# A change to a kernel

A Trainium2 kernel in raw Bass for eight cores. Each change is traced through the code before it is run; then its result is given, and at the end why.

## The inputs

From the reference program:

~~~python
kernel_name = 'mk_cond_seq_d4_seqx_r4_31fcd0'
~~~

The reference program's inputs, by name, type and shape, before any split over the cores:

~~~text
x: float32 [16, 256, 256]
cond_2048: float32 [16, 512]
mask_BxSx1_fk1: float32 [16, 256, 1]
mask_BxS_ff1: float32 [16, 256]
mask_BxS_ik0: int32 [16, 256]
L0_cond_ln_w: float32 [256]
L0_cond_ln_b: float32 [256]
L0_cond_Wq: float32 [256, 256]
L0_cond_bq: float32 [256]
L0_cond_Wk: float32 [256, 256]
L0_cond_bk: float32 [256]
L0_cond_Wv: float32 [256, 256]
L0_cond_bv: float32 [256]
L0_cond_W_emb: float32 [512, 512]
L0_cond_b_emb: float32 [512]
L0_cond_ln2_w: float32 [256]
L0_cond_ln2_b: float32 [256]
L0_cond_W_out: float32 [256, 256]
L0_cond_b_out: float32 [256]
L1_cond_norm_w: float32 [256]
L1_cond_norm_b: float32 [256]
L1_cond_q_w: float32 [256, 256]
L1_cond_q_b: float32 [256]
L1_cond_k_w: float32 [256, 256]
L1_cond_k_b: float32 [256]
L1_cond_v_w: float32 [256, 256]
L1_cond_v_b: float32 [256]
L1_cond_emb_w: float32 [512, 512]
L1_cond_emb_b: float32 [512]
L1_cond_sb_norm_w: float32 [256]
L1_cond_sb_norm_b: float32 [256]
L1_cond_out_w: float32 [256, 256]
L1_cond_out_b: float32 [256]
L2_cond_norm_scale: float32 [256]
L2_cond_norm_bias: float32 [256]
L2_cond_Wq: float32 [256, 256]
L2_cond_bq: float32 [256]
L2_cond_Wk: float32 [256, 256]
L2_cond_bk: float32 [256]
L2_cond_Wv: float32 [256, 256]
L2_cond_bv: float32 [256]
L2_cond_film_emb_W: float32 [512, 512]
L2_cond_film_emb_b: float32 [512]
L2_cond_film_norm_scale: float32 [256]
L2_cond_film_norm_bias: float32 [256]
L2_cond_film_out_W: float32 [256, 256]
L2_cond_film_out_b: float32 [256]
L3_cond_ln_g: float32 [256]
L3_cond_ln_b: float32 [256]
L3_cond_ada_w: float32 [768, 512]
L3_cond_ada_b: float32 [768]
L3_cond_in_proj_w: float32 [1024, 256]
L3_cond_conv_w: float32 [512, 4]
L3_cond_conv_b: float32 [512]
L3_cond_x_proj_w: float32 [96, 512]
L3_cond_dt_proj_w: float32 [512, 64]
L3_cond_dt_proj_b: float32 [512]
L3_cond_A_log: float32 [512, 16]
L3_cond_D_param: float32 [512]
L3_cond_out_proj_w: float32 [256, 512]
~~~

## The kernel

This version passes the check below. Parts that the changes do not touch are left out, as marked.

~~~python
from contextlib import ExitStack
import numpy as np
import concourse.bass as bass
from concourse import mybir
F32 = mybir.dt.float32
BF16 = mybir.dt.bfloat16
I32 = mybir.dt.int32
ALU = mybir.AluOpType
ACT = mybir.ActivationFunctionType
AX = mybir.AxisListType
P = 128
CORES = 8
B, T, D = 2, 256, 256
E = 512
TT = T // P
FT = D // P
KE = E // P
BT = B * T
EPS = 1e-5
LANES = range(B)
LINEAR_STEP = {0: 0, 2: 1}
HEADS = (8, 16, 16)
DI, N, RANK, TAPS = 2 * D, 16, 64, 4
MT = DI // P
XR = RANK + 2 * N
BC = slice(RANK, XR)
QUARTER = 32
BLOCKS = BT // P
SH = HEADS[1]
DH = D // SH
HG = 4
GROUPS_OF_HEADS = SH // HG
HEAD_ROWS = P // HG
MAX_ROW, MASK_ROW = DH, DH + 1
PADDED = GROUPS_OF_HEADS * P
VW = 32
VECTORS = tuple((f"{n}{l}", FT) for l in range(3) for n in ("ln_w", "ln_b")) \
# ... lines 38 to 41 left out
VECTOR_COLUMNS = sum(w for _, w in VECTORS)
ROWS = {0: ("bq", "bv", "b_out"), 1: ("bv", "b_out"), 2: ("bq", "bv", "b_out")}
class Signal:
    def __init__(self, sem, per=1):
        self.sem, self.per = sem, per
    def nth(self, step, n):
        return step * self.per + n
def wait(eng, signal, step, n=1):
    eng.wait_ge(signal.sem, signal.nth(step, n))
def k_tiles(dram):
    return dram.rearrange("(k p) n -> p k n", p=P)
def columns_of(vectors):
    at, views = 0, {}
    for name, width in VECTORS:
        views[name] = vectors[:, at:at + width]
        at += width
    return views
def stay_warm(pe, spare, ident, n):
    for _ in range(n):
        pe.matmul(spare[:, 0:P], ident[:], ident[:], start=True, stop=True)
class Persistent:
    def __init__(self, nc, ctx):
        def sb(name, shape, dt=F32):
            return ctx.enter_context(nc.sbuf_tensor(name, shape, dt))
# ... lines 66 to 83 left out
        self.mamba_w_in = ctx.enter_context(nc.semaphore("mamba_w_in"))
        self.stored = ctx.enter_context(nc.semaphore("stored"))
def attention_layers(nc, a, keep):
    used = []
    with ExitStack() as ctx:
        def sb(name, shape, dt=F32):
            return ctx.enter_context(nc.sbuf_tensor(name, shape, dt))
        def lanes(name, shape, dt=F32):
            return [sb(f"{name}_{p}", shape, dt) for p in LANES]
        def sem(name):
            used.append(nc.alloc_semaphore(name=name))
            return used[-1]
        def signals(name, per=1):
            return [Signal(sem(f"{name}_{p}"), per) for p in LANES]
        x, ident, col = keep.x, keep.ident, keep.col
        w = [sb("w0", [P, FT, 4, D]), None, sb("w2", [P, FT, 4, D])]
        Q, K, V, OUT = range(4)
# ... lines 101 to 104 left out
        keep2_raw = sb("keep2_raw", [P, B * TT], I32)
        keep2 = sb("keep2", [P, B * TT])
# ... lines 107 to 136 left out
        k_pad = lanes("k_pad", [P, GROUPS_OF_HEADS, T])
        q_pad = lanes("q_pad", [P, GROUPS_OF_HEADS, T])
# ... lines 139 to 143 left out
        probs = [t[:, at:at + HG * T].rearrange("p (h s t) -> p h s t", h=HG // 2, s=TT)
                 for t, at in ((flat[0], HG * T), (flat[1], HG * T), (flat[2], 0), (flat[2], HG * T))]
        y_heads = [flat[p][:, 0:HG * T].rearrange("p (g t) -> p g t", t=T) for p in LANES]
        y_rsum = lanes("y_rsum", [P, TT * SH])
        bank_a = [ctx.enter_context(nc.psum_tensor(f"bank_a_{p}", [P, 1024], F32)) for p in LANES]
        bank_b = [ctx.enter_context(nc.psum_tensor(f"bank_b_{p}", [P, 1024], F32)) for p in LANES]
        banks = [bank_a, bank_b]
        def upper(bank):
            return bank[:, 512:1024]
        emb_bank = [upper(bank) for bank in (bank_b[1], bank_a[0], bank_b[1], bank_a[0])]
        emb_ps = [upper(bank)[:, 0:2 * FT * B].rearrange("p (m b) -> p m b", b=B)
                  for bank in (bank_b[1], bank_b[1], bank_a[0], bank_b[1])]
        gate_bank = upper(bank_a[1])
        gate_ps = upper(bank_b[0]).rearrange("p (b d) -> p b d", b=B)
        key_slot, query_slot = [bank_a[p] for p in LANES], [bank_b[p] for p in LANES]
        value_slot = [bank_a[1], upper(bank_a[1])]
        raw_ring = [(bank_a[0], bank_b[0]), (bank_a[1], bank_b[1], bank_a[0])]
        score_ring = (bank_b[0], bank_a[0], bank_a[1])
        max_slot = [bank_b[0], bank_b[1]]
        head_slot, turn_slot = bank_b[1], [bank_a[0], bank_b[1]]
        def by_feat(bank):
            return bank[:, 0:FT * T].rearrange("p (f t) -> p f t", f=FT)
        def by_row(bank):
            return bank[:, 0:TT * D].rearrange("p (t f) -> p t f", t=TT)
        def by_group(bank):
            return bank[:].rearrange("p (g t) -> p g t", g=GROUPS_OF_HEADS)
        def by_pair(bank):
            return bank[:].rearrange("p (h s t) -> p h s t", h=HG // 2, s=TT)
        h_turn = [[by_feat(bank_a[1]), by_feat(upper(bank_a[1]))] if l == 1 else [by_feat(bank_a[p]) for p in LANES]
                  for l in range(3)]
        h_out = [[by_row(bank_b[0]), by_row(upper(bank_b[0]))] if l == 1 else [by_row(bank_b[p]) for p in LANES]
                 for l in range(3)]
        def by_head(rows_tile, heads):
            return rows_tile.rearrange("p t (h e) -> p (t h) e", h=heads)
        def x_lane(p):
            return x[:, p * TT:(p + 1) * TT, :]
        x_in = [sem(f"x_in{p}") for p in LANES]
        vec_in, cond_in, mask_in = sem("vec_in"), sem("cond_in"), [sem(f"mask_in{l}") for l in range(3)]
        w_in = [sem(f"w_in{l}") for l in range(3)]
        w0_in = [sem("w0_qk_in"), sem("w0_vo_in")]
        emb_in = [sem(f"emb_in{l}") for l in range(4)]
        gate_b_in = sem("gate_b_in")
        made, ident_made, filled, keep_made = sem("made"), sem("ident_made"), sem("filled"), sem("keep_made")
        eps_added = [sem(f"eps_added_{p}") for p in LANES]
        cond_ready, emb_rowed, emb_copied, emb_done, mod_step = (
            sem(n) for n in ("cond_ready", "emb_rowed", "emb_copied", "emb_done", "mod_step"))
        pad_made = signals("pad_made")
        gate_done, gate_ready, rate_step = (sem(n) for n in ("gate_done", "gate_ready", "rate_step"))
        N_FILLS = 3 * B
# ... lines 193 to 208 left out
        key_done, key_ready, query_done, query_ready = (
            signals(n) for n in ("key_done", "key_ready", "query_done", "query_ready"))
        raw_done, max_ready = signals("raw_done"), signals("max_ready")
        max_turned, query_shifted = signals("max_turned"), signals("query_shifted")
        scores_done, exp_ready, pv_done = signals("scores_done"), signals("exp_ready"), signals("pv_done")
        yh_ready, yh_turned, y_inverted = signals("yh_ready"), signals("yh_turned"), signals("y_inverted")
        def turn_rows(pe, target, source, done):
            for f in range(FT):
                for t in range(TT):
                    last = pe.transpose(target[:, f, t * P:(t + 1) * P], source[:, t, f * P:(f + 1) * P], ident[:])
            last.then_inc(done.sem, 1)
        def project_rows(pe, target, source, weight, done):
            for t in range(TT):
                for k in range(FT):
                    last = pe.matmul(target[:, t, :], source[:, k, t * P:(t + 1) * P], weight[:, k, :],
                                     start=(k == 0), stop=(k == FT - 1))
            last.then_inc(done.sem, 1)
        def project_feats(pe, bank, source, weight, done):
            for m in range(FT):
                for k in range(FT):
                    last = pe.matmul(by_feat(bank)[:, m, :], weight[:, k, m * P:(m + 1) * P], source[:, k, :],
                                     start=(k == 0), stop=(k == FT - 1))
            last.then_inc(done.sem, 1)
        MOD_STEPS = 5
        def embed_rows(pe, l):
            pe.wait_ge(cond_ready, 1)
            pe.wait_ge(emb_in[l], 16)
            for k in range(KE):
                last = pe.matmul(emb_bank[l][k * HEAD_ROWS:(k + 1) * HEAD_ROWS, :], cond_wide[:, k, :],
                                 emb_w[l][:, k, 0:2 * D], start=True, stop=True)
            if l == 3:
                for k in range(KE):
                    last = pe.matmul(gate_bank[k * HEAD_ROWS:(k + 1) * HEAD_ROWS, 0:D], cond_wide[:, k, :],
                                     emb_w[l][:, k, 2 * D:3 * D], start=True, stop=True)
            last.then_inc(emb_rowed, 1)
        def embed_columns(pe, l):
            pe.wait_ge(emb_copied, l + 1)
            for m in range(2 * FT):
                last = pe.matmul(emb_ps[l][:, m, :], emb_rows[l][:, m * P:(m + 1) * P], pick[:], start=True, stop=True)
            last.then_inc(emb_done, 1)
        def embed_gate(pe):
            for b in LANES:
                last = pe.matmul(gate_ps[:, b, :], pick_wide[:, b, :], emb_rows[3][:, 2 * D:3 * D], start=True, stop=True)
            last.then_inc(gate_done, 1)
        def tensor_begin(pe, l):
            for p in LANES:
                wait(pe, x_normed[p], l)
                turn_rows(pe, by_feat(bank_a[p]), rows[p], x_turned[p])
        def turn_normed_y(pe, l, p):
            wait(pe, y_normed[p], l)
            turn_rows(pe, h_turn[l][p], rows[p], h_turned[p])
        def project_h(pe, l, p):
            wait(pe, h_ready[p], l)
            project_rows(pe, h_out[l][p], feats[p], w_vo[:, :, 1, :] if l == 1 else w[l][:, :, OUT, :], out_done[p])
        def tensor_end(pe, l):
            for p in LANES:
                turn_normed_y(pe, l, p)
            if l == 0:
                stay_warm(pe, upper(bank_a[1]), ident, 4)
            for p in LANES:
                project_h(pe, l, p)
        def tensor_linear(pe, l):
# ... lines 271 to 278 left out
            else:
                pe.wait_ge(mod_step, 3 * MOD_STEPS)
            for p in LANES:
                project_rows(pe, by_row(upper(bank_a[p])), feats[p], w[l][:, :, V, :], v_done[p])
# ... lines 283 to 318 left out
        PAIRS_OF_HEADS = SH // 2
        def project_padded(pe, p, target, n, done, halves):
            for g in range(2 * halves[0], 2 * halves[-1] + 2):
                for k in range(FT):
                    last = pe.matmul(by_group(target[p])[:, g, :], w_pad[:, k, 1 - n, g * P:(g + 1) * P], feats[p][:, k, :],
                                     start=(k == 0), stop=(k == FT - 1))
                if g % 2 == 1:
                    last.then_inc(done[p].sem, 1)
        def head_rows(tile, j, g):
            return tile[j * HEAD_ROWS:(j + 1) * HEAD_ROWS, g, :]
        def scores(pe, slots, left, right, g, done):
            for half in range(TT):
                for j in range(HG):
                    last = pe.matmul(by_pair(slots[j // 2])[:, j % 2, half, :],
                                     head_rows(left, j, g)[:, half * P:(half + 1) * P], head_rows(right, j, g),
                                     start=True, stop=True)
            last.then_inc(done.sem, 1)
        def raw_slot(p, u):
            return raw_ring[p][u % len(raw_ring[p])]
        def raw_scores(pe, p, g):
            free = 2 * g + 2 - len(raw_ring[p])
            if free > 0:
                wait(pe, max_ready[p], 0, free)
            scores(pe, [raw_slot(p, 2 * g + i) for i in range(2)], q_pad[p], k_pad[p], g, raw_done[p])
        def score_unit(p, u):
            return p * PAIRS_OF_HEADS + u
        def key_scores(pe, p, g):
            n = score_unit(p, 2 * g)
            free = n + 2 - len(score_ring)
            if free > PAIRS_OF_HEADS:
                wait(pe, exp_ready[1], 0, free - PAIRS_OF_HEADS)
            elif free > 0:
                wait(pe, exp_ready[0], 0, free)
            scores(pe, [score_ring[(n + i) % len(score_ring)] for i in range(2)], k_pad[p], q_pad[p], g, scores_done[p])
        def turn_max(pe, p):
            wait(pe, max_ready[p], 0, PAIRS_OF_HEADS)
            for g in range(GROUPS_OF_HEADS):
                for half in range(TT):
                    last = pe.transpose(by_group(max_slot[p])[:, g, half * P:(half + 1) * P], negmax[p][:, half, g, :], ident[:])
            last.then_inc(max_turned[p].sem, 1)
        def weigh_values(pe, p, g):
            wait(pe, exp_ready[p], 0, 2 * g + 2)
            for half in range(TT):
                for j in range(HG):
                    last = pe.matmul(by_group(head_slot)[j * VW:(j + 1) * VW, g, :], v_heads[p][:, half, g * HG + j, :],
                                     probs[score_unit(p, 2 * g + j // 2) % len(probs)][:, j % 2, half, :],
                                     start=(half == 0), stop=(half == TT - 1))
            last.then_inc(pv_done[p].sem, 1)
        def turn_heads(pe, p):
            wait(pe, yh_ready[p], 0)
            for t in range(TT):
                for g in range(SH // HG):
                    last = pe.transpose(turn_slot[p][:, (t * 4 + g) * P:(t * 4 + g + 1) * P],
                                        y_heads[p][:, g, t * P:(t + 1) * P], ident[:])
            last.then_inc(yh_turned[p].sem, 1)
        def tensor_softmax(pe):
            l = 1
            wait(pe, feats_ready[0], l)
            project_padded(pe, 0, key_slot, 0, key_done, (0, 1))
            project_padded(pe, 0, query_slot, 1, query_done, (0, 1))
            wait(pe, feats_ready[1], l)
            project_padded(pe, 1, key_slot, 0, key_done, (0,))
            wait(pe, key_ready[0], 0, GROUPS_OF_HEADS)
            wait(pe, query_ready[0], 0, GROUPS_OF_HEADS)
            raw_scores(pe, 0, 0)
            project_padded(pe, 1, key_slot, 0, key_done, (1,))
            pe.wait_ge(mod_step, 2 * MOD_STEPS)
            project_padded(pe, 1, query_slot, 1, query_done, (0,))
            raw_scores(pe, 0, 1)
            project_padded(pe, 1, query_slot, 1, query_done, (1,))
            raw_scores(pe, 0, 2)
            wait(pe, key_ready[1], 0, GROUPS_OF_HEADS)
            for p in LANES:
                project_rows(pe, by_row(value_slot[p]), feats[p], w_vo[:, :, 0, :], v_done[p])
                if p == 0:
                    raw_scores(pe, 0, 3)
            wait(pe, query_ready[1], 0, GROUPS_OF_HEADS)
            for p in LANES:
                wait(pe, v_ready[p], l)
            raw_scores(pe, 1, 0)
            turn_max(pe, 0)
            for g in range(1, GROUPS_OF_HEADS):
                raw_scores(pe, 1, g)
            wait(pe, query_shifted[0], 0)
            wait(pe, max_ready[1], 0, PAIRS_OF_HEADS - 2)
            key_scores(pe, 0, 0)
            turn_max(pe, 1)
            for p in LANES:
                for g in range(GROUPS_OF_HEADS):
                    if g + 1 < GROUPS_OF_HEADS:
                        key_scores(pe, p, g + 1)
                    elif p == 0:
                        key_scores(pe, 1, 0)
                    if g == 0:
                        if p == 0:
                            wait(pe, query_shifted[1], 0)
                        else:
                            wait(pe, yh_ready[0], 0)
                    if p == 1 and g + 1 == GROUPS_OF_HEADS:
                        turn_heads(pe, 0)
                    weigh_values(pe, p, g)
            turn_heads(pe, 1)
            for p in LANES:
                turn_normed_y(pe, l, p)
                project_h(pe, l, p)
            embed_rows(pe, 2)
            embed_columns(pe, 2)
        def scalar_begin(act, l):
            for p in LANES:
                wait(act, x_turned[p], l)
                for f in range(FT):
                    last = act.activation(feats[p][:, f, :], by_feat(bank_a[p])[:, f, :], ACT.Identity,
                                          bias=col[f"ln_b{l}"][:, f:f + 1], scale=col[f"ln_w{l}"][:, f:f + 1])
                last.then_inc(feats_ready[p].sem, 1)
        def scalar_end(act, l):
            act.wait_ge(mod_step, MOD_STEPS * (l + 1))
            for p in LANES:
                wait(act, h_turned[p], l)
                for f in range(FT):
                    last = act.activation(feats[p][:, f, :], h_turn[l][p][:, f, :], ACT.Silu,
                                          bias=keep.mod_shift[l][:, f, p:p + 1], scale=keep.mod_scale[l][:, f, p:p + 1])
                last.then_inc(h_ready[p].sem, 1)
        def scalar_linear(act, l):
# ... lines 442 to 452 left out
            for p in LANES:
                wait(act, k_turned[p], i)
                act.activation(k_rows[p][:], by_row(bank_b[p]), ACT.Copy).then_inc(k_ready[p].sem, 1)
            wait(act, q_shifted[1], i)
            act.activation(q_rows[1][:], q_rows[1][:], ACT.Exp).then_inc(q_exp[1].sem, 1)
            for p in LANES:
                wait(act, q_turned[p], i)
                act.activation(q_feats[p][:], by_feat(upper(bank_b[p])), ACT.Copy).then_inc(q_ready[p].sem, 1)
        def copy_rows(act, l):
            act.wait_ge(emb_rowed, l + 1)
            last = act.activation(emb_rows[l][:, 0:2 * D], emb_bank[l], ACT.Copy)
            if l == 3:
                last = act.activation(emb_rows[l][:, 2 * D:3 * D], gate_bank[:, 0:D], ACT.Copy)
            last.then_inc(emb_copied, 1)
        def scalar_softmax(act):
            for p in LANES:
                for g in range(GROUPS_OF_HEADS):
                    wait(act, query_done[p], 0, g // 2 + 1)
                    act.activation(q_pad[p][:, g, :], by_group(query_slot[p])[:, g, :], ACT.Identity,
                                   bias=col["bq1"][:, g:g + 1]).then_inc(query_ready[p].sem, 1)
            act.activation(warm[:], keep.eps[:], ACT.Exp)
            for p in LANES:
                for u in range(PAIRS_OF_HEADS):
                    n = score_unit(p, u)
                    wait(act, scores_done[p], 0, u // 2 + 1)
                    if n >= PAIRS_OF_HEADS + len(probs):
                        wait(act, pv_done[1], 0, (u - len(probs)) // 2 + 1)
                    elif n >= len(probs):
                        wait(act, pv_done[0], 0, (n - len(probs)) // 2 + 1)
                    act.activation(probs[n % len(probs)], by_pair(score_ring[n % len(score_ring)]), ACT.Exp)\
                       .then_inc(exp_ready[p].sem, 1)
            act.activation(warm[:], keep.eps[:], ACT.Silu)
        def modulate(dve, l):
            shift, scale = (slice(0, FT), slice(FT, 2 * FT)) if l == 3 else (slice(FT, 2 * FT), slice(0, FT))
            n = MOD_STEPS * l
            dve.wait_ge(emb_done, l + 1)
            dve.tensor_tensor(emb[l][:], emb_ps[l], col[f"emb_b{l}"].unsqueeze(2).broadcast_to([P, 2 * FT, B]), ALU.add)\
               .then_inc(mod_step, 1)
            dve.wait_ge(mod_step, n + 1)
            dve.tensor_scalar(gain[l][:], emb[l][:, scale, :], 1.0, None, ALU.add).then_inc(mod_step, 1)
            dve.wait_ge(mod_step, n + 2)
            dve.tensor_tensor(keep.mod_scale[l][:], gain[l][:], col[f"mod_w{l}"].unsqueeze(2).broadcast_to([P, FT, B]),
                              ALU.mult).then_inc(mod_step, 1)
            dve.tensor_tensor(gain[l][:], gain[l][:], col[f"mod_b{l}"].unsqueeze(2).broadcast_to([P, FT, B]), ALU.mult)\
               .then_inc(mod_step, 1)
            dve.wait_ge(mod_step, n + 4)
            dve.tensor_tensor(keep.mod_shift[l][:], gain[l][:], emb[l][:, shift, :], ALU.add).then_inc(mod_step, 1)
        def row_stats(dve, p, source, done):
            for t in range(TT):
                dve.bn_stats(stats[p][:, t, :], source[:, t, :])
            dve.drain()
            for t in range(TT):
                last = dve.bn_aggr(mean_var[p][:, t, :], stats[p][:, t, :])
            last.then_inc(done.sem, 1)
        def row_norm(dve, p, l, source, rstd_done, done):
            wait(dve, rstd_done, l)
            for t in range(TT):
                last = dve.tensor_scalar(rows[p][:, t, :], source[:, t, :], mean_var[p][:, t, 0:1], rstd[p][:, t:t + 1],
                                         ALU.subtract, ALU.mult)
            last.then_inc(done.sem, 1)
        def gpsimd_bias(pool, l):
            for p in LANES:
                if l == 1 and p == 0:
                    wait(pool, key_ready[0], 0, 1)
                elif l == 2 and p == 0:
                    wait(pool, k_biased[0], 1)
                if l > 0:
                    wait(pool, v_ready[p], l - 1)
                pool.tensor_tensor(v_bias[p][:], row[l]["bv"].unsqueeze(1).broadcast_to([P, TT, D]),
                                   keep_row[l][:, p * TT:(p + 1) * TT].unsqueeze(2).broadcast_to([P, TT, D]), ALU.mult)\
                    .then_inc(bias_kept[p].sem, 1)
        def gpsimd_rstd(pool, l, after):
            for p in LANES:
                if after == "x":
                    row_rstd(pool, p, l, x_stats[p], x_rstd[p], 2 * l + 1)
                else:
                    row_rstd(pool, p, l, y_stats[p], y_rstd[p], 2 * l + 2)
        def row_rstd(pool, p, l, stats_done, done, nth):
            wait(pool, stats_done, l)
            pool.tensor_tensor(rstd[p][:], mean_var[p][:, :, 1], keep.eps[:], ALU.add).then_inc(eps_added[p], 1)
            pool.wait_ge(eps_added[p], nth)
            pool.tensor_tensor(rstd[p][:], rstd[p][:], keep.minus_half[:], ALU.pow).then_inc(done.sem, 1)
        def x_norms(dve, l):
            for p in LANES:
                row_norm(dve, p, l, x_lane(p), x_rstd[p], x_normed[p])
        def add_bias(dve, l):
            for p in LANES:
                dve.tensor_tensor(x_lane(p), x_lane(p), row[l]["b_out"].unsqueeze(1).broadcast_to([P, TT, D]), ALU.add)\
                   .then_inc(bias_added[p].sem, 1)
        def add_x(dve, l, p):
            wait(dve, out_done[p], l)
            wait(dve, bias_added[p], l)
            dve.tensor_tensor(x_lane(p), h_out[l][p], x_lane(p), ALU.add).then_inc(x_ready[p].sem, 1)
            if l < 2:
                wait(dve, x_ready[p], l)
                row_stats(dve, p, x_lane(p), x_stats[p])
        def vector_begin(dve):
            for p in LANES:
                dve.wait_ge(x_in[p], 16)
                row_stats(dve, p, x_lane(p), x_stats[p])
            x_norms(dve, 0)
        def vector_end(dve, l):
            if l == 1:
                for p in LANES:
                    copy_heads(dve, p)
                    divide_heads(dve, p)
                    wait(dve, y_ready[p], l)
                    row_stats(dve, p, y[p], y_stats[p])
                    row_norm(dve, p, l, y[p], y_rstd[p], y_normed[p])
            else:
                for p in LANES:
                    wait(dve, y_ready[p], l)
                    row_stats(dve, p, y[p], y_stats[p])
                for p in LANES:
                    row_norm(dve, p, l, y[p], y_rstd[p], y_normed[p])
            if l == 0:
                modulate(dve, 0)
            if l == 2:
                modulate(dve, 3)
                dve.wait_ge(gate_done, 1)
                dve.wait_ge(gate_b_in, 16)
                dve.tensor_tensor(keep.gate[:], gate_ps, gate_b[:].unsqueeze(1).broadcast_to([P, B, D]), ALU.add)\
                   .then_inc(gate_ready, 1)
            if l != 1:
                add_bias(dve, l)
            add_x(dve, l, 0)
            add_x(dve, l, 1)
            if l < 2:
                x_norms(dve, l + 1)
        def vector_linear(dve, l):
            i, v_first, heads = LINEAR_STEP[l], l == 2, HEADS[l]
            dh = D // heads
            n_q = TT * heads
            if l == 2:
                modulate(dve, 2)
            dve.wait_ge(mask_in[l], 16)
            for p in LANES:
                if l == 0:
                    dve.tensor_scalar(mask_bias[p][:], key_mask[l][:, p, :], 1.0, 1e6, ALU.subtract, ALU.mult)\
                       .then_inc(mask_made[p].sem, 1)
                else:
                    dve.tensor_scalar(mask_bias[p][:], key_mask[l][:, p, :], 1.0, -1e30, ALU.is_equal, ALU.mult)\
                       .then_inc(mask_made[p].sem, 1)
            for p in LANES:
                wait(dve, k_done[p], i)
                wait(dve, mask_made[p], i)
                for f in range(FT):
                    last = dve.scalar_tensor_tensor(k_feats[p][:, f, :], by_feat(bank_b[p])[:, f, :],
                                                    col[f"bk{l}"][:, f:f + 1], mask_bias[p][:], ALU.add, ALU.add)
                last.then_inc(k_biased[p].sem, 1)
# ... lines 603 to 655 left out
        def pad_key_mask(dve):
            dve.wait_ge(mask_in[1], 16 * B)
            for p in LANES:
                dve.tensor_scalar(mask_pad[p][:], mask_pad[p][:], 1.0, 1e6, ALU.subtract, ALU.mult).then_inc(pad_made[p].sem, 1)
        def vector_softmax(dve):
            l = 1
            def keys(p):
                wait(dve, pad_made[p], 0)
                for g in range(GROUPS_OF_HEADS):
                    wait(dve, key_done[p], 0, g // 2 + 1)
                    dve.scalar_tensor_tensor(k_pad[p][:, g, :], by_group(key_slot[p])[:, g, :], col["bk1"][:, g:g + 1],
                                             mask_pad[p][:], ALU.add, ALU.add).then_inc(key_ready[p].sem, 1)
            def maxima(p, g):
                wait(dve, raw_done[p], 0, g + 1)
                spots = negmax[p][:, :, g, :].rearrange("p s (j c) -> p j s c", c=HEAD_ROWS)[:, :, :, MAX_ROW]
                for i in range(2):
                    dve.tensor_reduce(spots[:, 2 * i:2 * i + 2, :], by_pair(raw_slot(p, 2 * g + i)), AX.X, ALU.max, negate=True)\
                       .then_inc(max_ready[p].sem, 1)
            def values(p):
                wait(dve, v_done[p], l)
                wait(dve, bias_kept[p], l)
                for t in range(TT):
                    last = dve.scalar_tensor_tensor(v_heads[p][:, t, :, 0:DH], by_row(value_slot[p])[:, t, :].rearrange("p (h e) -> p h e", e=DH),
                                                    keep_row[l][:, p * TT + t:p * TT + t + 1],
                                                    v_bias[p][:, t, :].rearrange("p (h e) -> p h e", e=DH), ALU.mult, ALU.add)
                last.then_inc(v_ready[p].sem, 1)
            def shift_query(p):
                wait(dve, max_turned[p], 0)
                dve.tensor_tensor(q_pad[p][:], by_group(max_slot[p]), q_pad[p][:], ALU.add).then_inc(query_shifted[p].sem, 1)
            modulate(dve, 1)
            add_bias(dve, l)
            keys(0)
            maxima(0, 0)
            keys(1)
            maxima(0, 1)
            maxima(0, 2)
            values(0)
            maxima(0, 3)
            values(1)
            maxima(1, 0)
            shift_query(0)
            for g in range(1, GROUPS_OF_HEADS):
                maxima(1, g)
            shift_query(1)
        def copy_heads(dve, p):
            wait(dve, pv_done[p], 0, GROUPS_OF_HEADS)
            dve.tensor_copy(y_heads[p], by_group(head_slot)).then_inc(yh_ready[p].sem, 1)
        def divide_heads(dve, p):
            wait(dve, yh_turned[p], 0)
            got = turn_slot[p][:].rearrange("p (n e) -> p n e", e=VW)
            dve.reciprocal(y_rsum[p][:], got[:, :, DH:DH + 1].rearrange("p n e -> p (n e)")).then_inc(y_inverted[p].sem, 1)
            wait(dve, y_inverted[p], 0)
            dve.tensor_tensor(by_head(y[p][:], SH), got[:, :, 0:DH], y_rsum[p][:].unsqueeze(2)
                              .broadcast_to([P, TT * SH, DH]), ALU.mult).then_inc(y_ready[p].sem, 1)
        with nc.Block() as block:
            @block.sync
            def _(sp):
# ... lines 713 to 722 left out
                for p in LANES:
                    sp.dma_start(mask_pad[p][:], a["mask"][1][p]).then_inc(mask_in[1], 16)
                for l in (1, 2, 3):
                    sp.dma_start(emb_w[l][:], k_tiles(a["emb_w"][l])).then_inc(emb_in[l], 16)
# ... lines 727 to 732 left out
                sp.dma_start(row_store[2][:], a["rows"][2].partition_broadcast(P)).then_inc(w_in[2], 16)
                sp.dma_start(key_mask[2][:], a["mask"][2].partition_broadcast(P)).then_inc(mask_in[2], 16)
                sp.dma_start(keep2_raw[:], a["keep2"]).then_inc(mask_in[2], 16)
            @block.gpsimd
            def _(pool):
                n = [0]
                def make(ins):
                    n[0] += 1
                    ins.then_inc(made, 1)
                    pool.wait_ge(made, n[0])
# ... lines 743 to 767 left out
                for p in LANES:
                    for part, value in ((negmax[p][:], 0.0), (v_heads[p][:, :, :, DH + 1:VW], 0.0),
                                        (v_heads[p][:, :, :, DH:DH + 1], 1.0)):
                        pool.memset(part, value).then_inc(filled, 1)
                gpsimd_rstd(pool, 0, "y")
                gpsimd_rstd(pool, 1, "x")
                pool.wait_ge(w_in[1], 16 * 3)
                gpsimd_bias(pool, 1)
                for mask, width in ((keep.row_mask4, QUARTER), (keep.row_mask2, 2 * QUARTER)):
                    make(pool.memset(mask[:], 0.0))
                    for first in range(0, P, width):
                        make(pool.affine_select(out=mask[:], in_=mask[:], compare_op=ALU.not_equal, fill=1.0,
                                                base=-first, pattern=[[-1, width]], channel_multiplier=1))
                pool.wait_ge(vec_in, 16)
                pool.wait_ge(ident_made, 1)
                make(pool.tensor_tensor(keep.skip[:], ident[:].unsqueeze(1).broadcast_to([P, MT, P]),
                                        col["d"].unsqueeze(2).broadcast_to([P, MT, P]), ALU.mult))
                gpsimd_rstd(pool, 1, "y")
                pool.wait_ge(keep_made, 1)
                pool.wait_ge(w_in[2], 16 * 2)
                gpsimd_rstd(pool, 2, "x")
                gpsimd_bias(pool, 2)
                gpsimd_rstd(pool, 2, "y")
            @block.tensor
            def _(pe):
                pe.wait_ge(ident_made, 1)
                stay_warm(pe, upper(bank_b[0]), ident, 12)
                tensor_begin(pe, 0)
                pe.wait_ge(w0_in[0], 16)
                tensor_linear(pe, 0)
                tensor_end(pe, 0)
                pe.wait_ge(mod_step, MOD_STEPS)
                embed_rows(pe, 1)
                stay_warm(pe, bank_a[1], ident, 8)
                embed_columns(pe, 1)
                tensor_begin(pe, 1)
# ... lines 804 to 810 left out
            def _(act):
                act.dma_start(keep.vectors[:], a["vectors"]).then_inc(vec_in, 16)
                act.dma_start(row_store[0][:], a["rows"][0].partition_broadcast(P)).then_inc(w_in[0], 16)
                act.dma_start(key_mask[0][:], a["mask"][0].partition_broadcast(P)).then_inc(mask_in[0], 16)
                act.wait_ge(vec_in, 16)
                scalar_begin(act, 0)
# ... lines 817 to 832 left out
            def _(dve):
                vector_begin(dve)
                dve.wait_ge(vec_in, 16)
                dve.wait_ge(w_in[0], 16)
                dve.wait_ge(rate_step, 1)
                dve.tensor_scalar(keep.decay_rate[:], keep.decay_rate[:], -1.0, None, ALU.mult).then_inc(rate_step, 1)
                dve.wait_ge(made, 15)
                vector_linear(dve, 0)
                vector_end(dve, 0)
                pad_key_mask(dve)
                dve.wait_ge(w_in[1], 16 * 3)
                dve.wait_ge(mask_in[2], 16 * 2)
                dve.tensor_scalar(keep2[:], keep2_raw[:], 1.0, None, ALU.not_equal).then_inc(keep_made, 1)
                dve.wait_ge(filled, KE + N_FILLS)
                vector_softmax(dve)
                vector_end(dve, 1)
                dve.wait_ge(w_in[2], 16 * 2)
                vector_linear(dve, 2)
                vector_end(dve, 2)
                for p in LANES:
                    wait(dve, x_ready[p], 2)
    nc.all_engine_barrier()
    nc.clear_and_free_semaphores(used)
    nc.all_engine_barrier()
GROUPS = ((0, 4), (4, 2), (6, 4), (10, 2), (12, 4))
FOURS, TWOS = (0, 2, 4), (1, 3)
PAIRS = N // 2
LAG = 2
TAIL = 4
def mamba(nc, a, keep, out):
    l = 3
    ND, NH, NS = 4, 3, 3
    WHOLE_PAIRS = MT * PAIRS - TAIL // 2
    WHOLE = MT * N - TAIL
    with ExitStack() as ctx:
        def sb(name, shape, dt=F32):
            return ctx.enter_context(nc.sbuf_tensor(name, shape, dt))
        def ps(name, shape):
            return ctx.enter_context(nc.psum_tensor(name, shape, F32))
        def sem(name):
            return ctx.enter_context(nc.semaphore(name))
# ... lines 874 to 899 left out
        def bank(i):
            return fours[:, i * BT:(i + 1) * BT] if i < 4 else twos[:, (i - 4) * BT:(i - 3) * BT]
# ... lines 902 to 926 left out
        def dt_bank(m):
            return bank(4) if m == 0 else front[:]
        def by_element(view):
            return view.rearrange("p (b t) -> p b t", b=B)
        def block_columns(view, k):
            return view.rearrange("p (t k) -> p t k", k=BLOCKS)[:, :, k]
        def inflow_view(i, n):
            first, count = GROUPS[i]
            tile = fours if count == 4 else twos
            return tile[:].rearrange("p (t j) -> p t j", j=count)[:, :, n - first]
        def group_of(n):
            return max(i for i, (first, _) in enumerate(GROUPS) if first <= n)
        def spread_b(eng, i):
            first, count = GROUPS[i]
            if count == 4:
                view = spread[i][:].rearrange("p k (t j) -> p k t j", j=4)
                mask, shape = keep.row_mask4, [P, BLOCKS, QUARTER, 4]
            else:
                view = spread[i][:].rearrange("p k (t j) -> p k t j", j=2)
                mask, shape = keep.row_mask2, [P, BLOCKS, 2 * QUARTER, 2]
            eng.tensor_tensor(view, b_t[:, :, first:first + count].unsqueeze(2).broadcast_to(shape),
                              mask[:].unsqueeze(1).unsqueeze(3).broadcast_to(shape), ALU.mult)\
               .then_inc(spread_ready[i], 1)
        def make_dtu(eng, m):
            eng.wait_ge(dt_ready, m + 1)
            eng.wait_ge(u_ready, m + 1)
            eng.tensor_tensor(dtu[:], dt[m % 2][:], u_act[:, m, :], ALU.mult).then_inc(dtu_ready, 1)
        PART_ORDER = [(b, q) for b in LANES for q in range(WHOLE_PAIRS, MT * PAIRS)]
        def lane_columns(b):
            return slice(b * T, (b + 1) * T)
        def see_part(eng, b, q):
            j, at = q - (MT - 1) * PAIRS, lane_columns(b)
            return eng.tensor_tensor(seen[q % NS][:, :, at], state[q % NH][:, :, at], c_rep[:, 2 * j:2 * j + 2, at], ALU.mult)
        with nc.Block() as block:
            @block.sync
            def _(sp):
                sp.wait_ge(bc_copied, 1)
                sp.dma_start(a["c_dram"], bc_rows[RANK + N:XR, :]).then_inc(c_out, 16)
                sp.wait_ge(c_out, 16)
                for j in range(N // 2):
                    sp.dma_start(c_rep[:, 2 * j:2 * j + 2, :], a["c_dram"][2 * j:2 * j + 2].partition_broadcast(P))\
                      .then_inc(c_in[j], 16)
                for b in LANES:
                    sp.wait_ge(out_ready, b + 1)
                    sp.dma_start(out[b].rearrange("(t p) d -> p t d", p=P), out_rows[:, b * TT:(b + 1) * TT, :])\
                      .then_inc(keep.stored, 16)
                sp.wait_ge(keep.stored, 16 * B)
# ... lines 974 to 1011 left out
                def project_in(out_tile, e, done):
                    for k in range(FT):
                        last = pe.matmul(out_tile, keep.in_w[:, k, e * P:(e + 1) * P], feats[:, k, :],
                                         start=(k == 0), stop=(k == FT - 1))
                    last.then_inc(done, 1)
                def project_dbl(m):
                    pe.wait_ge(u_ready, m + 1)
                    pe.matmul(dbl_bank[0:XR, :], keep.x_w[:, m, :], u_act[:, m, :], start=(m == 0), stop=(m == MT - 1))\
                      .then_inc(dbl_done, 1)
                def project_dt(m):
                    if m >= 3:
                        pe.wait_ge(y_ready, m - 2)
                    pe.matmul(dt_bank(m), keep.dt_w[:, m * P:(m + 1) * P], dt_rows[:], start=True, stop=True)\
                      .then_inc(dt_done, 1)
                def turn_b():
                    for k in range(BLOCKS):
                        last = pe.transpose(b_bank[:, k, :], block_columns(bc_rows[RANK:RANK + N, :], k),
                                            ident[RANK:RANK + N, RANK:RANK + N])
                    last.then_inc(b_turned, 1)
                def turn_dtu(m):
                    pe.wait_ge(dtu_ready, m + 1)
                    for k in range(BLOCKS):
                        last = pe.transpose(front[:, k * P:(k + 1) * P], block_columns(dtu[:], k), ident[:])
                    last.then_inc(dtu_turned, 1)
# ... lines 1036 to 1051 left out
                def add_y(q):
                    m, j = divmod(q, PAIRS)
                    pe.wait_ge(seen_ready, q + 1)
                    if j == 0 and m > 0:
                        pe.wait_ge(y_copied, m)
                    for i in range(2):
                        for k in range(BLOCKS):
                            last = pe.matmul(y_bank[:, k, :], seen[q % NS][:, i, k * P:(k + 1) * P], ident[:], is_transpose=True,
                                             start=(j == 0 and i == 0 and k == 0), stop=(k == BLOCKS - 1),
                                             skip_group_check=True)
                    last.then_inc(y_added, 1)
                def turn_y(m):
                    pe.wait_ge(dtu_t_ready, min(m + 3, MT))
                    if m >= 2:
                        pe.wait_ge(y_ready, m)
                    pe.matmul(front[:], keep.skip[:, m, :], u_act[:, m, :], start=True, stop=False, skip_group_check=True)
                    pe.wait_ge(y_copied, m + 1)
                    for k in range(BLOCKS):
                        last = pe.matmul(front[:, k * P:(k + 1) * P], y_rows[:, k, :], ident[:], is_transpose=True,
                                         start=False, stop=(k == BLOCKS - 1), skip_group_check=True)
                    last.then_inc(y_summed, 1)
                def turn_y_last(b):
                    m, target = MT - 1, lane_bank[b]
                    if b == 0:
                        pe.wait_ge(y_ready, m)
                    else:
                        pe.wait_ge(y_copied, MT)
                    pe.matmul(target, keep.skip[:, m, :], u_act[:, m, lane_columns(b)], start=True, stop=False,
                              skip_group_check=True)
                    pe.wait_ge(y_copied, MT)
                    for k in range(TT):
                        pe.matmul(target[:, k * P:(k + 1) * P], y_rows[:, b * TT + k, :], ident[:], is_transpose=True,
                                  start=False, stop=False, skip_group_check=True)
                def project_out(b, m):
                    for t in range(TT):
                        last = pe.matmul(out_bank[b][:, t, :], y_gated[:, m, b * T + t * P:b * T + (t + 1) * P],
                                         keep.gated_out_w[:, b, m, :], start=(m == 0 and t == 0),
                                         stop=(m == MT - 1 and t == TT - 1), skip_group_check=True)
                    if m == MT - 1:
                        last.then_inc(out_done, 1)
# ... lines 1092 to 1163 left out
            def _(act):
# ... lines 1165 to 1177 left out
                def copy_dtu(m):
                    act.wait_ge(dtu_turned, m + 1)
                    act.activation(dtu_t[m % 2][:].rearrange("p k d -> p (k d)"), front[:], ACT.Copy).then_inc(dtu_t_ready, 1)
                def copy_y(m):
                    act.wait_ge(y_added, min(PAIRS * (m + 1), WHOLE_PAIRS))
                    act.activation(y_rows[:], y_bank[:], ACT.Copy).then_inc(y_copied, 1)
                for b in LANES:
                    act.wait_ge(x_turned, b + 1)
# ... lines 1186 to 1193 left out
                def make_u(m):
                    act.wait_ge(conv_ready, m + 1)
                    act.activation(u_act[:, m, :], u_act[:, m, :], ACT.Silu).then_inc(u_ready, 1)
                def make_z(m):
                    act.wait_ge(z_done, m + 1)
                    act.activation(z_act[:, m, :], z_bank[m], ACT.Silu).then_inc(z_ready, 1)
# ... lines 1200 to 1205 left out
                act.wait_ge(dbl_done, MT)
                act.activation(dt_rows[:], dbl_bank[0:RANK, :], ACT.Copy).then_inc(dbl_ready, 1)
                act.wait_ge(b_turned, 1)
                act.activation(b_t[:], b_bank, ACT.Copy).then_inc(b_ready, 1)
                for part in range(3):
                    soften(0, part)
# ... lines 1212 to 1233 left out
            def _(dve):
# ... lines 1235 to 1263 left out
                def make_relu(m):
                    dve.wait_ge(soft_step, 1)
                    dve.tensor_scalar(dt_bank(m), dt_bank(m), col["dt_b"][:, m:m + 1], 0.0, ALU.add, ALU.max)\
                       .then_inc(relu_ready, 1)
                def make_dt(m):
                    dve.wait_ge(soft_step, 3 * m + 3)
                    dve.wait_ge(relu_ready, m + 1)
                    dve.tensor_tensor(dt[m % 2][:], dt_bank(m), soft[:], ALU.add).then_inc(dt_ready, 1)
                def scan(m, n):
                    s, i = m * N + n, group_of(n)
                    if n == GROUPS[i][0]:
                        dve.wait_ge(inflow_done, m * len(GROUPS) + i + 1)
                    dve.wait_ge(decay_ready, s + 1)
                    if n % 2 == 0 and s // 2 >= NH:
                        dve.wait_ge(seen_ready, s // 2 - NH + 1)
                    dve.tensor_tensor_scan(state[s // 2 % NH][:, n % 2, :], decay[s % ND][:], inflow_view(i, n), 0.0,
                                           ALU.mult, ALU.add).then_inc(state_ready, 1)
                def scan_part(b, n):
                    s, i, at = (MT - 1) * N + n, group_of(n), lane_columns(b)
                    if b == 0:
                        if n == GROUPS[i][0]:
                            dve.wait_ge(inflow_done, MT * len(GROUPS))
                        dve.wait_ge(decay_ready, s + 1)
                        if n % 2 == 0:
                            dve.wait_ge(seen_ready, s // 2 - NH + 1)
                    dve.tensor_tensor_scan(state[s // 2 % NH][:, n % 2, at], decay[s % ND][:, at], inflow_view(i, n)[:, at], 0.0,
                                           ALU.mult, ALU.add).then_inc(part_ready, 1)
                def finish_y(m):
                    dve.wait_ge(y_summed, m + 1)
                    dve.tensor_tensor(y_gated[:, m, :], front[:], z_act[:, m, :], ALU.mult).then_inc(y_ready, 1)
# ... lines 1294 to 1328 left out
def network(nc, a, out):
    with ExitStack() as ctx:
        keep = Persistent(nc, ctx)
        attention_layers(nc, a, keep)
        mamba(nc, a, keep, out)
def kernel(**inputs):
# ... lines 1335 to 1338 left out
    def tensor(name, per_core):
        per_core = [np.ascontiguousarray(v) for v in per_core]
        for c in range(CORES):
            arrays[c]["given_" + name] = per_core[c % len(per_core)]
        return nc.dram_tensor("given_" + name, per_core[0].shape, mybir.dt.from_np(per_core[0].dtype), kind="ExternalInput").ap()
    def split(name, layout=lambda v: v):
        return [layout(given[name][c * B:(c + 1) * B]) for c in range(CORES)]
    def columns(v):
        return v.reshape(-1, P).T
# ... lines 1348 to 1356 left out
    def padded(v):
        spread = np.zeros(v.shape[:-1] + (GROUPS_OF_HEADS, HG, HEAD_ROWS), v.dtype)
        spread[..., 0:DH] = v.reshape(v.shape[:-1] + (GROUPS_OF_HEADS, HG, DH))
        return spread.reshape(v.shape[:-1] + (PADDED,))
# ... lines 1361 to 1363 left out
    def padded_mask(m):
        rows = np.ones((len(m), HG, HEAD_ROWS, T), m.dtype)
        rows[:, :, MASK_ROW] = m[:, None]
        return rows.reshape(len(m), P, T)
# ... lines 1368 to 1379 left out
    a = {
# ... lines 1381 to 1392 left out
        "keep2": tensor("keep2", split("mask_BxS_ik0", columns)),
        "in_w": tensor("in_proj", [ssm["in_proj_w"].T]), "x_w": tensor("x_proj", [ssm["x_proj_w"].T]),
        "dt_w": tensor("dt_proj", [ssm["dt_proj_w"].T]), "out_w": tensor("out_proj", [ssm["out_proj_w"].T]),
        "c_dram": nc.dram_tensor("c_rows", (N, BT), F32).ap(),
    }
    out = nc.dram_tensor("out", (B, T, D), F32, kind="ExternalOutput").ap()
# ... lines 1399 to 1402 left out
~~~

## The check

Each version is built for the chip and then run in the instruction-level simulator with its race detector on. The run must end, and the outputs must be finite and agree with the reference within bounds. A version can fail by a data race, a semaphore race, a deadlock, NaN or inf, wrong values, a read of memory that it has not written, or a refusal by the build. The simulator fills memory that was never written with NaN and refuses most reads of bytes that still belong to an earlier tile.

## Change 1, to the kernel above

~~~diff
--- before.py
+++ after.py
@@ -155,12 +155,12 @@
                   for bank in (bank_b[1], bank_b[1], bank_a[0], bank_b[1])]
         gate_bank = upper(bank_a[1])
         gate_ps = upper(bank_b[0]).rearrange("p (b d) -> p b d", b=B)
-        key_slot, query_slot = [bank_a[p] for p in LANES], [bank_b[p] for p in LANES]
-        value_slot = [bank_a[1], upper(bank_a[1])]
-        raw_ring = [(bank_a[0], bank_b[0]), (bank_a[1], bank_b[1], bank_a[0])]
-        score_ring = (bank_b[0], bank_a[0], bank_a[1])
-        max_slot = [bank_b[0], bank_b[1]]
-        head_slot, turn_slot = bank_b[1], [bank_a[0], bank_b[1]]
+        key_slot, query_slot = [bank_a[0], bank_b[0]], [bank_b[0], bank_b[0]]
+        value_slot = [bank_b[0], upper(bank_b[0])]
+        raw_ring = (bank_a[1], bank_b[1], bank_a[0])
+        score_ring = (bank_b[0], bank_b[1], bank_a[1])
+        max_slot = [bank_b[0], bank_a[0]]
+        head_slot, turn_slot = bank_a[0], [bank_b[1], bank_a[0]]
         def by_feat(bank):
             return bank[:, 0:FT * T].rearrange("p (f t) -> p f t", f=FT)
         def by_row(bank):
@@ -333,15 +333,17 @@
                                      head_rows(left, j, g)[:, half * P:(half + 1) * P], head_rows(right, j, g),
                                      start=True, stop=True)
             last.then_inc(done.sem, 1)
-        def raw_slot(p, u):
-            return raw_ring[p][u % len(raw_ring[p])]
-        def raw_scores(pe, p, g):
-            free = 2 * g + 2 - len(raw_ring[p])
-            if free > 0:
-                wait(pe, max_ready[p], 0, free)
-            scores(pe, [raw_slot(p, 2 * g + i) for i in range(2)], q_pad[p], k_pad[p], g, raw_done[p])
         def score_unit(p, u):
             return p * PAIRS_OF_HEADS + u
+        def raw_slot(p, u):
+            return raw_ring[score_unit(p, u) % len(raw_ring)]
+        def raw_scores(pe, p, g):
+            free = score_unit(p, 2 * g) + 2 - len(raw_ring)
+            if free > PAIRS_OF_HEADS:
+                wait(pe, max_ready[1], 0, free - PAIRS_OF_HEADS)
+            elif free > 0:
+                wait(pe, max_ready[0], 0, free)
+            scores(pe, [raw_slot(p, 2 * g + i) for i in range(2)], q_pad[p], k_pad[p], g, raw_done[p])
         def key_scores(pe, p, g):
             n = score_unit(p, 2 * g)
             free = n + 2 - len(score_ring)
@@ -374,28 +376,29 @@
         def tensor_softmax(pe):
             l = 1
             wait(pe, feats_ready[0], l)
-            project_padded(pe, 0, key_slot, 0, key_done, (0, 1))
-            project_padded(pe, 0, query_slot, 1, query_done, (0, 1))
+            project_padded(pe, 0, key_slot, 0, key_done, (0,))
+            project_padded(pe, 0, query_slot, 1, query_done, (0,))
+            project_padded(pe, 0, key_slot, 0, key_done, (1,))
             wait(pe, feats_ready[1], l)
-            project_padded(pe, 1, key_slot, 0, key_done, (0,))
+            pe.wait_ge(mod_step, 2 * MOD_STEPS)
+            wait(pe, key_ready[0], 0, 2)
+            wait(pe, query_ready[0], 0, 2)
+            raw_scores(pe, 0, 0)
+            project_padded(pe, 0, query_slot, 1, query_done, (1,))
             wait(pe, key_ready[0], 0, GROUPS_OF_HEADS)
+            raw_scores(pe, 0, 1)
             wait(pe, query_ready[0], 0, GROUPS_OF_HEADS)
-            raw_scores(pe, 0, 0)
-            project_padded(pe, 1, key_slot, 0, key_done, (1,))
-            pe.wait_ge(mod_step, 2 * MOD_STEPS)
-            project_padded(pe, 1, query_slot, 1, query_done, (0,))
-            raw_scores(pe, 0, 1)
-            project_padded(pe, 1, query_slot, 1, query_done, (1,))
+            project_padded(pe, 1, key_slot, 0, key_done, (0, 1))
             raw_scores(pe, 0, 2)
             wait(pe, key_ready[1], 0, GROUPS_OF_HEADS)
+            project_padded(pe, 1, query_slot, 1, query_done, (0, 1))
+            raw_scores(pe, 0, 3)
+            wait(pe, query_ready[1], 0, GROUPS_OF_HEADS)
             for p in LANES:
                 project_rows(pe, by_row(value_slot[p]), feats[p], w_vo[:, :, 0, :], v_done[p])
-                if p == 0:
-                    raw_scores(pe, 0, 3)
-            wait(pe, query_ready[1], 0, GROUPS_OF_HEADS)
+            raw_scores(pe, 1, 0)
             for p in LANES:
                 wait(pe, v_ready[p], l)
-            raw_scores(pe, 1, 0)
             turn_max(pe, 0)
             for g in range(1, GROUPS_OF_HEADS):
                 raw_scores(pe, 1, g)
@@ -481,6 +484,8 @@
                         wait(act, pv_done[0], 0, (n - len(probs)) // 2 + 1)
                     act.activation(probs[n % len(probs)], by_pair(score_ring[n % len(score_ring)]), ACT.Exp)\
                        .then_inc(exp_ready[p].sem, 1)
+            wait(act, pv_done[1], 0, GROUPS_OF_HEADS)
+            act.activation(y_heads[1], by_group(head_slot), ACT.Copy).then_inc(yh_ready[1].sem, 1)
             act.activation(warm[:], keep.eps[:], ACT.Silu)
         def modulate(dve, l):
             shift, scale = (slice(0, FT), slice(FT, 2 * FT)) if l == 3 else (slice(FT, 2 * FT), slice(0, FT))
@@ -553,8 +558,8 @@
             x_norms(dve, 0)
         def vector_end(dve, l):
             if l == 1:
+                copy_heads(dve)
                 for p in LANES:
-                    copy_heads(dve, p)
                     divide_heads(dve, p)
                     wait(dve, y_ready[p], l)
                     row_stats(dve, p, y[p], y_stats[p])
@@ -585,6 +590,8 @@
             n_q = TT * heads
             if l == 2:
                 modulate(dve, 2)
+                dve.wait_ge(mask_in[2], 16 * 2)
+                dve.tensor_scalar(keep2[:], keep2_raw[:], 1.0, None, ALU.not_equal).then_inc(keep_made, 1)
             dve.wait_ge(mask_in[l], 16)
             for p in LANES:
                 if l == 0:
@@ -682,24 +689,23 @@
             def shift_query(p):
                 wait(dve, max_turned[p], 0)
                 dve.tensor_tensor(q_pad[p][:], by_group(max_slot[p]), q_pad[p][:], ALU.add).then_inc(query_shifted[p].sem, 1)
-            modulate(dve, 1)
-            add_bias(dve, l)
             keys(0)
             maxima(0, 0)
+            maxima(0, 1)
             keys(1)
-            maxima(0, 1)
             maxima(0, 2)
+            maxima(0, 3)
             values(0)
-            maxima(0, 3)
             values(1)
             maxima(1, 0)
             shift_query(0)
             for g in range(1, GROUPS_OF_HEADS):
                 maxima(1, g)
             shift_query(1)
-        def copy_heads(dve, p):
-            wait(dve, pv_done[p], 0, GROUPS_OF_HEADS)
-            dve.tensor_copy(y_heads[p], by_group(head_slot)).then_inc(yh_ready[p].sem, 1)
+            add_bias(dve, l)
+        def copy_heads(dve):
+            wait(dve, pv_done[0], 0, GROUPS_OF_HEADS)
+            dve.tensor_copy(y_heads[0], by_group(head_slot)).then_inc(yh_ready[0].sem, 1)
         def divide_heads(dve, p):
             wait(dve, yh_turned[p], 0)
             got = turn_slot[p][:].rearrange("p (n e) -> p n e", e=VW)
@@ -840,9 +846,8 @@
                 vector_linear(dve, 0)
                 vector_end(dve, 0)
                 pad_key_mask(dve)
+                modulate(dve, 1)
                 dve.wait_ge(w_in[1], 16 * 3)
-                dve.wait_ge(mask_in[2], 16 * 2)
-                dve.tensor_scalar(keep2[:], keep2_raw[:], 1.0, None, ALU.not_equal).then_inc(keep_made, 1)
                 dve.wait_ge(filled, KE + N_FILLS)
                 vector_softmax(dve)
                 vector_end(dve, 1)
~~~

### Trace

1. The diff, in order.
 - Bank map: new `key_slot`, `query_slot`, `value_slot`, one `raw_ring` of three, `score_ring`, `max_slot`, `head_slot`, `turn_slot`.
 - `raw_slot`/`raw_scores`: indexed by `score_unit` across both lanes, with waits on `max_ready[0]` or `max_ready[1]`.
 - `tensor_softmax`: PE order and waits for keys, queries, raw scores and values.
 - `scalar_softmax`: ScalarE copies `head_slot` to `y_heads[1]` and increments `yh_ready[1]`.
 - `vector_end(1)`: one `copy_heads(dve)` ahead of the lane loop.
 - `vector_linear(2)`: gains the `keep2` instruction, its `mask_in[2]` wait and the `keep_made` increment.
 - `vector_softmax`: `modulate` leaves, `add_bias` goes last, maxima are reordered; `copy_heads` handles lane 0 only.
 - Main DVE stream: `modulate(dve, 1)` after `pad_key_mask`; the `keep2` lines are removed.

2. Bank map, start of the softmax layer. Each tensor is `[P, 1024]` F32, 4096 bytes, so two PSUM banks; `by_group` puts groups 0 and 1 in the lower one and 2 and 3 in the upper. Key 0 goes to a0 after `feats_ready[0]`, so its transpose in a0 has been read. Query 0 half 0 goes to lower b0. PE writes one half while a reader takes the other, and the Trainium skill's PSUM page says different banks may be accessed together.

3. Does `raw_scores(0,0)` overwrite live data in a1 and b1? Units 0 and 1 map to a1 and b1. Lane 1's transpose in a1 was read before `feats_ready[1]`. `emb_ps[1]` sits in upper b1 and `modulate(1)` reads it; `pe.wait_ge(mod_step, 2 * MOD_STEPS)` stands before these scores. Its operands are group 0, covered by `key_ready` 2 and `query_ready` 2.

4. Raw ring, by hand.
 - (0,1): units 2, 3 in a0, a1; free = 1, so unit 0 has been read; a0's keys are covered by `key_ready[0]` 4.
 - (0,2): units 4, 5 in b1, a0; free = 3 covers units 1 and 2.
 - (0,3): units 6, 7 in a1, b1; free = 5 covers units 3 and 4.
 - (1,0): units 8, 9 in a0, a1; free = 7, `max_ready[0]` >= 7 covers units 5 and 6.
 - (1,1): units 10, 11 in b1, a0; free = 9, so `max_ready[1]` >= 1 covers unit 8; unit 7 is covered by `turn_max(0)` waiting for 8.
 - (1,3): units 14, 15 in a0, a1; free = 13, `max_ready[1]` >= 5 covers units 11 and 12.
 The ring holds.

5. b0's succession: query 0, key 1 (after `query_ready[0]` 4), query 1 (after `key_ready[1]` 4), values (after `query_ready[1]` 4), maxima 0 (after both `v_ready`), scores unit 0 (after `query_shifted[0]`). Each successor waits for its predecessor's reader. DVE order `keys(0)`, `maxima(0,0)`, `maxima(0,1)`, `keys(1)` matches PE's issue order, so no wait runs backwards here.

6. Score ring (b0, b1, a1). `key_scores(0,0)` uses b0 and b1; b1's last raw unit is 13, covered by `max_ready[1]` >= 6. `key_scores(0,1)` uses a1 and b0; raw unit 15 is covered by `turn_max(1)` waiting for 8, and exp unit 0 by free = 1. A middle trip, n = 8, uses a1 and b0 with free = 7, covering units 5 and 6. The last, n = 14, uses a1 and b0 with `exp_ready[1]` >= 5, covering units 11 and 12.

7. Heads in a0. `turn_max(1)` writes a0 and `shift_query(1)` reads it; PE waits `query_shifted[1]` before the first `weigh_values(0,0)`. Lane 1 waits `yh_ready[0]`. `turn_heads(0)` overwrites b1, whose last score is unit 13 (u = 5); `weigh_values(1,2)` has already waited `exp_ready[1]` >= 6. `turn_heads(1)` overwrites a0 after `yh_ready[1]`, now incremented by ScalarE once `pv_done[1]` is 4.

8. The new ScalarE copy: `activation(y_heads[1], by_group(head_slot), ACT.Copy)` has shape [P, 4, 256], PSUM in and SBUF out, which the skill's PSUM page allows ScalarE. `y_heads[1]` is the lower half of `flat[1]`; `probs[1]` is the upper half, so they do not overlap. PE can finish `weigh_values(1,3)` without this copy, since `turn_heads(0)` needs only DVE's `yh_ready[0]`.

9. `modulate(dve, 1)` earlier: it waits `emb_done` >= 2, from `embed_columns(1)`, which PE issues before `tensor_begin(1)` and which needs `mod_step` 5 from `modulate(0)`. ScalarE's `copy_rows(1)` call is in a left-out line. No printed wait makes a cycle. `add_bias(1)` still precedes `add_x(1)`.

10. The moved `keep2` instruction: who waits on `keep_made`? The unchanged Pool stream reads, in order: `gpsimd_rstd(pool, 1, "y")`, `pool.wait_ge(keep_made, 1)`, `pool.wait_ge(w_in[2], 16 * 2)`, `gpsimd_rstd(pool, 2, "x")`, `gpsimd_bias(pool, 2)`. Nothing of layer 2's x statistics runs on Pool until `keep_made` is 1.

11. Where does DVE now increment it? Inside `vector_linear(dve, 2)`, after `modulate(dve, 2)`. The DVE stream is `vector_softmax(dve)`, `vector_end(dve, 1)`, `dve.wait_ge(w_in[2], 16 * 2)`, `vector_linear(dve, 2)`, so all of `vector_end(dve, 1)` must pass first.

12. Does `vector_end(dve, 1)` need Pool past that wait? It ends with `if l < 2: x_norms(dve, l + 1)`, that is `x_norms(dve, 2)`. `row_norm` there starts with `wait(dve, rstd_done, l)` on `x_rstd[0]`, l = 2: `nth(2, 1)` = 2 * 1 + 1 = 3. The third increment of `x_rstd[0]` comes from `row_rstd` in `gpsimd_rstd(pool, 2, "x")`; layers 0 and 1 give the first two. So DVE waits for 3 with the signal at 2, while Pool waits for `keep_made` 1 with the semaphore at 0.

13. Could another increment release either side? The only printed `.then_inc(keep_made, 1)` is the moved one; the removed line in the main DVE stream was its former place and ran before the softmax. Lines 603 to 655 belong to the body of `vector_linear` or just after it, also behind `vector_end(1)` if called there. The cycle does not depend on timing: DVE in `x_norms(2)` needs Pool, and Pool needs a later DVE instruction.

14. Weighing. The bank rotation, raw ring, score ring and ScalarE head copy close on printed waits. The certain fault is the `keep_made` cycle at the passage from layer 1 to layer 2, met on every schedule. No earlier race was found. `scalar_linear`, `tensor_linear` and parts of `vector_linear` are left out, but none of them stands before the stuck DVE wait with a printed way to raise `keep_made`. The forecast is a deadlock.

Verdict before the run: it deadlocks (chance of passing: 2 in 100).

### Result

The version deadlocked.

~~~text
DeadlockException: Deadlock detected!
simulate(): machine quiescent with 5 timeline(s) still parked — deadlock:
  Core 0: DVE waits for PL, PL waits for DVE.
  Core 0: DVE is stuck at I-1251 (EventSemaphore, just before kernel.py:515): x_rstd_0 (Sem137) is 2 and must be >= 3. PL I-202 (TensorTensor, kernel.py:539) would add 1, but comes 5 instructions after I-197, where PL is stuck.
  Core 0: PL is stuck at I-197 (EventSemaphore, just before kernel.py:537): keep_made (Sem122) is 0 and must be >= 1. DVE I-1268 (TensorScalarPtr, kernel.py:594) would add 1, but comes 17 instructions after I-1251, where DVE is stuck.
  Core 0: ACT is stuck at I-962 (EventSemaphore, just before kernel.py:433): x_turned_0 (Sem141) is 2 and must be >= 3. PE I-723 (Matmult, kernel.py:218) would add 1, but comes 4 instructions after I-719, where PE is stuck.
  Core 0: PE is stuck at I-719 (EventSemaphore, just before kernel.py:218): x_normed_0 (Sem139) is 2 and must be >= 3. DVE I-1253 (TensorScalarPtr, kernel.py:515) would add 1, but comes 2 instructions after I-1251, where DVE is stuck.
  Core 0: SP is stuck at I-1386 (EventSemaphore, just after kernel.py:741): barrier_Pool_Activation_PE_DVE_SP_release (Sem97) is 0 and must be >= 1. PL I-1389 (EventSemaphore) would add 4, but comes 26 instructions after I-197, where PL is stuck; 4 more instructions would add to it.
~~~

## Trying a fix

Step 12 found it: DVE I-1251 needs x_rstd_0 at 3 from Pool I-202, while Pool I-197 needs keep_made at 1 from DVE I-1268. Only gpsimd_bias(pool, 2) needs keep2 on Pool, so moving Pool's wait behind the x statistics breaks the cycle and keeps DVE's moved instruction.

~~~diff
--- before.py
+++ after.py
@@ -790,7 +790,7 @@
                                         col["d"].unsqueeze(2).broadcast_to([P, MT, P]), ALU.mult))
                 gpsimd_rstd(pool, 1, "y")
-                pool.wait_ge(keep_made, 1)
                 pool.wait_ge(w_in[2], 16 * 2)
                 gpsimd_rstd(pool, 2, "x")
+                pool.wait_ge(keep_made, 1)
                 gpsimd_bias(pool, 2)
                 gpsimd_rstd(pool, 2, "y")
~~~

Pool can now raise x_rstd to 3 for both lanes, DVE leaves x_norms(2) and reaches the keep2 instruction, and its increment releases gpsimd_bias(pool, 2). The bias still waits for keep2 before reading it. The remaining risk is a left-out line of layer 2 that reads keep2 on DVE without a wait, or a later fault the deadlock hid. The run already passed the new bank rotation of layer 1 without a race report. Chance of passing: 88 in 100.

The patched version passed the check.

The pass confirms the cycle is gone; no chip ran it. The patch cures it, keeps all of the change and adds no wait. "Only gpsimd_bias(pool, 2) needs keep2 on Pool" is not fully shown: the definition of `keep_row` is left out, so that gpsimd_bias(pool, 2) reads keep2 rests on a guess. `pool.wait_ge(w_in[2], 16 * 2)` still precedes the x statistics, whose printed lines read no layer 2 weights; it too could move behind them.

## Why change 1 failed

The rule is in the code: a semaphore's increment must not stand behind a wait that only an instruction after the wait that needs this increment can meet. Before the change the `keep2` instruction ran ahead of `vector_softmax(dve)`, after waits that need no Pool instruction behind Pool's own wait for `keep_made`. The Trainium skill's page on debugging hangs lists an unsatisfiable set of semaphore waits as a cause of hangs, so a chip would hang too (not run).

The trace in hindsight. The forecast was right for the right cause. Steps 10 to 13 decided it, and they hold. Step 13 passes over `vector_linear(dve, 0)`, which runs the unprinted part of that body ahead of `vector_end(dve, 1)` as well; `keep_made` at 0 in the message shows that nothing there raised it. Step 4 skips scores (1,2): units 12 and 13 in a1 and b1, with free = 11, so `max_ready[1]` >= 3 covers units 9 and 10. Step 9 left `copy_rows(1)` to unprinted lines; the failing run got past `modulate(dve, 1)`, and the patched version keeps that order. The patched version also keeps the bank map, rings and ScalarE head copy of steps 2 to 8, and the check found no fault in them; a chip did not run them.

To carry over. When an instruction that raises a semaphore moves later in one engine's stream, list what the waiting engine issues after its wait, and check that the moved instruction's engine needs none of it, directly or through another engine, before reaching the new place.
